# A change to a kernel

A Trainium2 kernel in raw Bass. Each change is traced through the code before it is run; then its result is given, and at the end why.

## The inputs

The reference program's inputs, by name, type and shape:

~~~text
dense_ctx: float32 [2048, 16]
ids: int32 [2048, 40]
tbl_0: float32 [1000, 32]
tbl_1: float32 [12500, 32]
tbl_2: float32 [1250, 32]
tbl_3: float32 [1250, 32]
tbl_4: float32 [12500, 32]
tbl_5: float32 [125000, 32]
tbl_6: float32 [125000, 32]
tbl_7: float32 [125000, 32]
tbl_8: float32 [12500, 32]
tbl_9: float32 [1250, 32]
tbl_10: float32 [1000, 32]
tbl_11: float32 [12500, 32]
tbl_12: float32 [12500, 32]
tbl_13: float32 [12500, 32]
tbl_14: float32 [125000, 32]
tbl_15: float32 [125000, 32]
tbl_16: float32 [1250, 32]
tbl_17: float32 [125000, 32]
tbl_18: float32 [12500, 32]
tbl_19: float32 [12500, 32]
tbl_20: float32 [12500, 32]
tbl_21: float32 [12500, 32]
tbl_22: float32 [1250, 32]
tbl_23: float32 [1250, 32]
tbl_24: float32 [1000, 32]
tbl_25: float32 [12500, 32]
tbl_26: float32 [12500, 32]
tbl_27: float32 [1250, 32]
tbl_28: float32 [1250, 32]
tbl_29: float32 [12500, 32]
tbl_30: float32 [1000, 32]
tbl_31: float32 [12500, 32]
tbl_32: float32 [12500, 32]
tbl_33: float32 [12500, 32]
tbl_34: float32 [1000, 32]
tbl_35: float32 [12500, 32]
tbl_36: float32 [1250, 32]
tbl_37: float32 [1250, 32]
tbl_38: float32 [1000, 32]
tbl_39: float32 [1000, 32]
W_top1: float32 [796, 512]
b_top1: float32 [512]
W_top2: float32 [512, 256]
b_top2: float32 [256]
W_top3: float32 [256, 1]
L0_rec_bilinear_matrices: float32 [780, 32, 32]
~~~

## The kernel

This version passes the check below. Lines that stand in the diff are not repeated here, as marked.

~~~python
import numpy as np
import concourse.bass as bass
import concourse.mybir as mybir
from contextlib import ExitStack
F32 = mybir.dt.float32
F16 = mybir.dt.float16
BF16 = mybir.dt.bfloat16
I32 = mybir.dt.int32
ALU = mybir.AluOpType
ACT = mybir.ActivationFunctionType
P = 128
FIELDS, DIM = 40, 32
BATCH, DENSE = 2048, 16
H1, H2 = 512, 256
CF = P // DIM
CHUNKS = FIELDS // CF
PAIRS = FIELDS * (FIELDS - 1) // 2
ROWS = [256, 512, 512, 512, 256]
OFF = [sum(ROWS[:o]) for o in range(len(ROWS))]
BLOCKS = len(ROWS)
NB = max(ROWS)
SUBS = NB // P
assert sum(ROWS) == BATCH
CHUNK_OF_STEP = [CHUNKS - 1 - c for c in range(CHUNKS)]
UNITS = [(a, J) for a in CHUNK_OF_STEP for J in range(CHUNKS - 1, a - 1, -1)]
NU = len(UNITS)
FIRST_UNIT = [UNITS.index((a, CHUNKS - 1)) for a in CHUNK_OF_STEP]
UPT = 8
ZT = (NU + UPT - 1) // UPT
DENSE_SLOT = UPT - 1
assert NU % UPT == UPT - 1 and DENSE == CF * CF
def slot_runs():
    runs = []
    for t in range(ZT):
        ks = range(t * UPT, min(NU, (t + 1) * UPT))
        for a in CHUNK_OF_STEP:
            js = [UNITS[k][1] for k in ks if UNITS[k][0] == a]
            if js:
                first = min(k for k in ks if UNITS[k][0] == a) - t * UPT
                runs.append((t, a, min(js), max(js), first))
    return runs
RUNS = slot_runs()
SLOT = {(a, J): slot + J - lo for _, a, lo, hi, slot in RUNS for J in range(lo, hi + 1)}
def rows_of(k):
    a, J = UNITS[k]
    return range(CF - 1) if a == J else range(CF)
def half_rows(ks, h):
    return [r for r in range(2 * h, 2 * h + 2) if any(r in rows_of(k) for k in ks)]
CYCLES, FIRST_CYCLE = [], []
for _o in range(BLOCKS):
    _k = 0
    FIRST_CYCLE.append(len(CYCLES))
    while _k < NU:
        _ks = [_k]
        while (len(_ks) * ROWS[_o] < NB and _ks[-1] + 1 < NU and (_ks[-1] + 1) % UPT
               and UNITS[_ks[-1] + 1][0] == UNITS[_k][0]):
            _ks.append(_ks[-1] + 1)
        CYCLES.append((_o, _ks))
        _k += len(_ks)
G = len(CYCLES)
FIRST_CYCLE.append(G)
CYCLE_OF = {(o, k): g for g, (o, ks) in enumerate(CYCLES) for k in ks}
def pair(i, j):
    return i * (FIELDS - 1) - i * (i - 1) // 2 + (j - i - 1)
W_WIDTH = [P * (CHUNKS - a) for a in CHUNK_OF_STEP]
W_START = [sum(W_WIDTH[:c]) for c in range(CHUNKS)]
W_COLS = sum(W_WIDTH)
W1_LOADS = []
for _t, _a, _lo, _hi, _slot in RUNS:
    for _i in range(CF * _a, CF * _a + CF):
        _j = max(CF * _lo, _i + 1)
        if _j < CF * _hi + CF:
            W1_LOADS.append((_t, DIM * (_i - CF * _a) + CF * _slot + _j - CF * _lo, pair(_i, _j), CF * _hi + CF - _j))
for _r in range(CF):
# ... lines 75 to 98 stand in the diff
        _cycles = max(1, _share * _n // (NU - 2)) if _job else _share * _n // (NU - 2)
        if _job:
            place(_job, _parts, FIRST_CYCLE[_o] + _at, _cycles)
        _at += _cycles
    assert _at <= _n
for _j in range(RESULTS):
    JOBS.append(("mlp", BLOCKS - 1, _j))
JOB = {job: n for n, job in enumerate(JOBS)}
# ... lines 107 to 131 stand in the diff
            return ctx.enter_context(nc.sbuf_tensor(name, shape, dt))
        def ps(name, shape):
            return ctx.enter_context(nc.psum_tensor(name, shape, F32))
        def sem(name):
            return ctx.enter_context(nc.semaphore(name))
        NL = len(LOOKED)
# ... lines 138 to 144 stand in the diff
        ones = sb("ones", [KP, ONES, CF, NB], BF16)
        rows = sb("rows", [P, R_SLOTS, SUBS, CF, DIM])
# ... lines 147 to 155 stand in the diff
        W3 = sb("W3", [P, H2 // P])
        b1 = sb("b1", [P, H1 // P])
        b2 = sb("b2", [P, H2 // P])
# ... lines 159 to 164 stand in the diff
        idx_rows = nc.dram_tensor("idx_rows", (NL, BATCH), F16).ap()
        U = ps("U", [P, 2 * U_SLOTS, NB])
        bank_z = ps("bank_z", [P, NB])
        misc = ps("misc", [P, NB])
        ids_loaded = sem("ids_loaded")
        W_zeroed, stage_zeroed, W1_zeroed = sem("W_zeroed"), sem("stage_zeroed"), sem("W1_zeroed")
# ... lines 171 to 181 stand in the diff
        turned, turn_kept = sem("turned"), sem("turn_kept")
        W_landed = [sem(f"W_landed{c}") for c in range(CHUNKS)]
        mlp_loaded = sem("mlp_loaded")
        U_made, multiplied, summed = sem("U_made"), sem("multiplied"), sem("summed")
        z_kept = sem("z_kept")
        mlp_full, misc_kept = sem("mlp_full"), sem("misc_kept")
        y_stored = sem("y_stored")
# ... lines 189 to 196 stand in the diff
        @block.sync
        def _(sp):
            sp.dma_start(idx[:], ids.rearrange("(t p) f -> p t f", p=P)).then_inc(ids_loaded, 16)
            def load_W(c):
                for r in range(CF):
                    i = CF * CHUNK_OF_STEP[c] + r
                    if i < FIELDS - 1:
                        sp.dma_start(W[r * DIM:(r + 1) * DIM, W_START[c] + (r + 1) * DIM:W_START[c] + W_WIDTH[c]
                                       ].rearrange("d (j e) -> d j e", e=DIM),
# ... lines 206 to 220 stand in the diff
                for t in range(ROWS[o] // P):
                    sp.dma_start(dense[:, t, :, CF * DENSE_SLOT:],
                                 dense_ctx[OFF[o] + t * P:OFF[o] + t * P + P, :].rearrange("p (r s) -> p r s", s=CF)
                                 ).then_inc(dense_loaded, 16)
            def store_y(o):
                sp.wait_ge(misc_kept, JOB[("mlp", o, RESULTS - 1)] + 1)
# ... lines 227 to 248 stand in the diff
            sp.dma_start(W2[:], W_top2.rearrange("(m p) n -> p m n", p=P)).then_inc(mlp_loaded, 16)
            with nc.allow_non_contiguous_dma(reason="biases and output column, a few values"):
# ... lines 251 to 265 stand in the diff
        def _(pool):
            nc.gpsimd.memset(ident[:], 0.0).then_inc(ident_made, 1)
            nc.gpsimd.iota(row_of_i[:], pattern=[[1, KC]], base=0, channel_multiplier=KC).then_inc(row_of_made, 1)
            pool.wait_ge(ident_made, 1)
            nc.gpsimd.affine_select(out=ident[:], in_=ident[:], compare_op=ALU.not_equal, fill=1.0, base=0,
                                    pattern=[[-1, P]], channel_multiplier=1).then_inc(ident_made, 1)
            pool.wait_ge(ids_loaded, 16)
# ... lines 273 to 279 stand in the diff
                            out=rows[:, n % R_SLOTS, t, f, :], out_offset=None, in_=tables[field][:, :],
                            in_offset=bass.IndirectOffsetOnAxis(
                                ap=idx[:, OFF[o] // P + t, field:field + 1], axis=0),
# ... lines 283 to 294 stand in the diff
                if at >= Z_SLOTS:
                    before = (at - Z_SLOTS) // ZT
                    act.wait_ge(mlp_full, before * RESULTS + H1 // P)
                nc.scalar.activation(z[:, at % Z_SLOTS, 0:ROWS[o]], bank_z[:, 0:ROWS[o]], ACT.Copy
                                     ).then_inc(z_kept, 1)
            def keep_turn(o, c):
                n, N = TURN[(o, c)], ROWS[o]
                at = 2 * (U_USE[("turn", o, c)] % U_SLOTS)
# ... lines 303 to 322 stand in the diff
                act.wait_ge(mlp_full, o * RESULTS + j + 1)
                if j < H1 // P:
                    done = nc.scalar.activation(h1[:, j, 0:N], bank[:, 0:N], ACT.Relu, bias=b1[:, j:j + 1])
                elif j < RESULTS - 1:
                    m = j - H1 // P
                    done = nc.scalar.activation(h2[:, m, 0:N], bank[:, 0:N], ACT.Relu, bias=b2[:, m:m + 1])
                else:
                    if o:
                        act.wait_ge(y_stored, o * 16)
# ... lines 332 to 342 stand in the diff
                    if ks[-1] % UPT == UPT - 1 or ks[-1] == NU - 1:
# ... lines 344 to 349 stand in the diff
                            keep_look(o, j)
                        else:
                            keep_mlp(o, j, misc)
                for o, c in TURN_AT[g]:
                    keep_turn(o, c)
            for j in range(RESULTS):
# ... lines 356 to 394 stand in the diff
                N, R = ROWS[o], len(half_rows(ks, h))
                at = 2 * (U_USE[("half", g, h)] % U_SLOTS)
                if 2 * g + h >= P_SLOTS:
                    dve.wait_ge(summed, (2 * g + h - P_SLOTS) // 2 + 1)
                dve.wait_ge(U_made, 2 * g + h + 1)
                slots = [x_slot(o, UNITS[k][1]) for k in ks]
                m = 0
                while m < len(ks):
                    n = 1
                    while m + n < len(ks) and slots[m + n] == slots[m] + n:
                        n += 1
                    last = nc.vector.tensor_tensor(
                        prod[:, (2 * g + h) % P_SLOTS, 0:R, m * N:(m + n) * N].rearrange("p r (m n) -> p r m n", m=n),
                        U[:, at:at + R, m * N:(m + n) * N].rearrange("p r (m n) -> p r m n", m=n),
# ... lines 409 to 442 stand in the diff
                last.then_inc(ones_used, 1)
            def wait_U(user):
                n = U_USE[user]
                if n >= U_SLOTS:
                    prior = U_USERS[n - U_SLOTS]
                    if prior[0] == "half":
                        pe.wait_ge(multiplied, 2 * prior[1] + prior[2] + 1)
                    else:
                        pe.wait_ge(turn_kept, TURN[prior[1:]] + 1)
                return 2 * (n % U_SLOTS)
            def turn(o, c):
                n = TURN[(o, c)]
# ... lines 455 to 461 stand in the diff
                last.then_inc(turned, 1)
            def project(g):
                o, ks = CYCLES[g]
# ... lines 465 to 474 stand in the diff
                second = wait_U(("half", g, 1))
                for h, at in enumerate((first, second)):
                    for m, k in enumerate(ks):
                        at_W = W_START[c] + (UNITS[k][1] - a) * P
                        for r in half_rows(ks, h):
                            last = nc.tensor.matmul(U[:, at + r % 2, m * N:(m + 1) * N],
                                                    W[r * DIM:(r + 1) * DIM, at_W:at_W + P],
                                                    x_T[r * DIM:(r + 1) * DIM, x_slot(o, a), 0:N],
                                                    start=True, stop=True, skip_group_check=True)
                    last.then_inc(U_made, 1)
# ... lines 485 to 491 stand in the diff
                    slot = SLOT[UNITS[k]]
                    sel = select[:, CF * (UPT - 1 - slot):CF * (UPT - 1 - slot) + DIM]
                    for r in rows_of(k):
                        users = [q for q in range(t * UPT, min(NU, t * UPT + UPT)) if r in rows_of(q)]
                        last = nc.tensor.matmul(bank_z[r * DIM:(r + 1) * DIM, 0:N], sel,
                                                prod[:, (2 * g + r // 2) % P_SLOTS, r % 2, m * N:(m + 1) * N],
                                                start=(k == users[0]), stop=(k == users[-1] and t < ZT - 1),
                                                skip_group_check=True)
                if ks[-1] == NU - 1:
                    pe.wait_ge(dense_loaded, 16 * sum(ROWS[:o + 1]) // P)
                    for h in range(N // P):
                        for r in range(CF):
                            last = nc.tensor.matmul(bank_z[r * DIM:(r + 1) * DIM, h * P:(h + 1) * P],
                                                    dense[:, h, r, :], ident[:], start=False, stop=True,
                                                    skip_group_check=True)
                last.then_inc(summed, 1)
            def mlp(o, j, t, bank):
                N, depth = ROWS[o], MLP_DEPTH[j]
                if o == 0 and j == 0 and t == 0:
                    pe.wait_ge(mlp_loaded, 16 * MLP_LOADS)
                if j == 0:
                    pe.wait_ge(z_kept, o * ZT + t + 1)
                for q in range(CF if j < RESULTS - 1 else 1):
                    if j < H1 // P:
                        lhs = W1[:, t, j * P + q * DIM:j * P + (q + 1) * DIM]
                        rhs = z[:, (o * ZT + t) % Z_SLOTS, 0:N]
                    elif j < RESULTS - 1:
                        m = j - H1 // P
                        lhs = W2[:, t, m * P + q * DIM:m * P + (q + 1) * DIM]
                        rhs = h1[:, t, 0:N]
                    else:
                        lhs, rhs = W3[:, t:t + 1], h2[:, t, 0:N]
                    res = bank[q * DIM:(q + 1) * DIM, 0:N] if j < RESULTS - 1 else bank[0:1, 0:N]
                    last = nc.tensor.matmul(res, lhs, rhs, start=(t == 0), stop=(t == depth - 1),
                                            skip_group_check=True)
                if t == depth - 1:
# ... lines 528 to 539 stand in the diff
                    project(g + 1)
                if g >= 1:
                    sum_up(g - 1)
                for kind, o, j, i in MISC_AT[g]:
                    if kind == "look":
                        look(o, j, i)
                    else:
                        if i == 0:
                            pe.wait_ge(misc_kept, JOB[(kind, o, j)])
                        mlp(o, j, i, misc)
                for o, c in TURN_AT[g]:
                    turn(o, c)
            sum_up(G - 1)
            o, n = BLOCKS - 1, JOB[("mlp", BLOCKS - 1, 0)]
            pe.wait_ge(misc_kept, n)
            for t in range(ZT):
                for j in range(H1 // P):
                    mlp(o, j, t, misc if j == 0 else U[:, j - 1, :])
            for t in range(H1 // P):
                pe.wait_ge(misc_kept, n + t + 1)
                for j in (4, 5):
                    mlp(o, j, t, U[:, j - 1, :])
            for t in range(H2 // P):
                pe.wait_ge(misc_kept, n + 4 + t + 1)
                mlp(o, 6, t, U[:, 5, :])
def kernel(**inputs):
    import concourse.bacc as bacc
    from concourse.bass_utils import run_bass_kernel_spmd
    nc = bacc.Bacc("TRN2", target_bir_lowering=False, num_devices=1)
    arrays, args = {}, {}
    for name, value in inputs.items():
        a = np.ascontiguousarray(value)
        arrays["in_" + name] = a
        args[name] = nc.dram_tensor("in_" + name, a.shape, mybir.dt.from_np(a.dtype), kind="ExternalInput").ap()
    out = nc.dram_tensor("out_y", (BATCH, 1), F32, kind="ExternalOutput").ap()
    dlrm_tower(nc, args["dense_ctx"], args["ids"], [args[f"tbl_{f}"] for f in range(FIELDS)], args["W_top1"],
               args["b_top1"], args["W_top2"], args["b_top2"], args["W_top3"], args["L0_rec_bilinear_matrices"], out)
    r = run_bass_kernel_spmd(nc, [arrays], core_ids=[0])
    return r.results[0]["out_y"]
~~~

## The check

Each version is built for the chip and then run in the instruction-level simulator with its race detector on. The run must end, and the outputs must be finite and agree with the reference within bounds. A version can fail by a data race, a semaphore race, a deadlock, NaN or inf, wrong values, a read of memory that it has not written, or a refusal by the build. The simulator fills memory that was never written with NaN and refuses most reads of bytes that still belong to an earlier tile. The race detector takes semaphore waits and drains, with what follows from them, as order. Queue order serves between TensorE's matmuls and transposes, except in the row-tile case below; on another engine it does not order a compute instruction's write after an earlier compute instruction's read, whatever the distance. It also counts as data races, when nothing orders them, two engines on one PSUM bank and 32-partition quadrant, reads included; two matmuls from different row tiles of one tiling mode into one bank and quadrant; and two Pool instructions in which different Q7 cores both read or both write the same 16 partitions, the cores being counted from each operand's start partition. A wait on an engine's compute instruction covers its earlier compute instructions. Most reads of SBUF or PSUM bytes last written under another tensor's name are refused, padding included.

## Change 1, to the kernel above

~~~diff
--- before.py
+++ after.py
@@ -75,24 +75,47 @@
     W1_LOADS.append((ZT - 1, DIM * _r + CF * DENSE_SLOT, PAIRS + CF * _r, CF))
 MLP_LOADS = len(W1_LOADS) + 4
 KC, KP = 10, 125
-LOOKED = [36, 37, 38, 39, 0, 2, 3]
-GROUPS = [(9, [36, 37, 38, 39]), (0, [0, 2, 3])]
-VOCAB = {36: 1250, 37: 1250, 38: 1000, 39: 1000, 0: 1000, 2: 1250, 3: 1250}
-GATHERED = [[f for f in range(CF) if CF * a + f not in LOOKED] for a in CHUNK_OF_STEP]
-GROUP_OF_STEP = {CHUNK_OF_STEP.index(a): q for q, (a, _) in enumerate(GROUPS)}
+GROUPS = [[36, 37, 38, 39], [0, 9, 2, 3], [28, 30, 34, 27], [16, 24, 22, 23]]
+LOOKED = [f for fs in GROUPS for f in fs]
+VOCAB = {0: 1000, 24: 1000, 30: 1000, 34: 1000, 38: 1000, 39: 1000, 2: 1250, 3: 1250, 9: 1250, 16: 1250,
+         22: 1250, 23: 1250, 27: 1250, 28: 1250, 36: 1250, 37: 1250}
+LOOKS = [[2, 3, 1]] + [[0, 2, 3, 1] if o <= 1 else [0, 1] for o in range(1, BLOCKS)]
+LOOKED_IN = [[f for q in LOOKS[o] for f in GROUPS[q]] for o in range(BLOCKS)]
+GATHERED = [[[f for f in range(CF) if CF * a + f not in LOOKED_IN[o]] for a in CHUNK_OF_STEP] for o in range(BLOCKS)]
+def runs(places):
+    found = []
+    for p in places:
+        if found and p == found[-1][1] + 1:
+            found[-1][1] = p
+        else:
+            found.append([p, p])
+    return found
+def looked_runs(q):
+    found = []
+    for s, field in enumerate(GROUPS[q]):
+        J, f = divmod(field, CF)
+        if found and found[-1][0] == J and found[-1][1] + found[-1][3] == f:
+            found[-1][3] += 1
+        else:
+            found.append([J, f, s, 1])
+    return found
 MLP_DEPTH = [ZT] * (H1 // P) + [H1 // P] * (H2 // P) + [H2 // P]
 RESULTS = len(MLP_DEPTH)
-JOBS = [("look", 0, 0)]
+JOBS = [("look", 0, q) for q in LOOKS[0][:2]]
 MISC_AT = {g: [] for g in range(-1, G)}
 def place(job, parts, first, cycles):
     JOBS.append(job)
     for i in range(parts):
         MISC_AT[first + i * cycles // parts].append(job + (i,))
 def shares(o):
-    found = [(("mlp", o - 1, j), ZT, 7) for j in range(H1 // P)] if o else [(None, 0, 28)]
-    found.append((("look", o, 1), KC, 8))
-    found += [(("mlp", o - 1, j), MLP_DEPTH[j], w) for j, w in ((4, 4), (5, 4), (6, 1))] if o else [(None, 0, 9)]
-    return found + ([(("look", o + 1, 0), KC, 8)] if o + 1 < BLOCKS else [])
+    wide = o + 1 < BLOCKS and 2 in LOOKS[o + 1]
+    if o:
+        found = [(("mlp", o - 1, j), ZT, 5 if wide else 6) for j in range(H1 // P)]
+        found[2:2] = [(("look", o, 1), KC, 7 if wide else 6)]
+        found += [(("mlp", o - 1, j), MLP_DEPTH[j], w) for j, w in ((4, 3), (5, 3), (6, 1))]
+    else:
+        found = [(None, 0, 10), (("look", o, 1), KC, 9), (None, 0, 5)]
+    return found + ([(("look", o + 1, q), KC, 6 if wide else 8) for q in LOOKS[o + 1][:-1]] if o + 1 < BLOCKS else [])
 for _o in range(BLOCKS):
     _at, _n = 0, FIRST_CYCLE[_o + 1] - FIRST_CYCLE[_o] - 1
     for _job, _parts, _share in shares(_o):
@@ -107,25 +130,25 @@
 JOB_PARTS = {job: KC if job[0] == "look" else MLP_DEPTH[job[2]] for job in JOBS}
 LOOK_ORDER = [job[1:] for job in JOBS if job[0] == "look"]
 LOOK_PART = {(o, q, k): n * KC + k for n, (o, q) in enumerate(LOOK_ORDER) for k in range(KC)}
-TURN_AT = {g: [] for g in range(-1, G)}
+TURN_AT = {g: [] for g in range(-2, G)}
 for _o in range(BLOCKS):
     for _c in range(CHUNKS):
-        if GATHERED[_c]:
-            TURN_AT[max(-1, CYCLE_OF[(_o, FIRST_UNIT[_c])] - (3 if _o else 2))].append((_o, _c))
-TURNS = [t for g in range(-1, G) for t in TURN_AT[g]]
+        if GATHERED[_o][_c]:
+            TURN_AT[max(-2, CYCLE_OF[(_o, FIRST_UNIT[_c])] - (3 if _o else 2))].append((_o, _c))
+TURNS = [t for g in range(-2, G) for t in TURN_AT[g]]
 TURN = {t: n for n, t in enumerate(TURNS)}
 U_SLOTS = 3
-U_USERS = []
+U_USERS = [("turn",) + t for t in TURN_AT[-2]]
 for _g in range(-1, G):
     if _g + 1 < G:
         U_USERS += [("half", _g + 1, 0), ("half", _g + 1, 1)]
     U_USERS += [("turn",) + t for t in TURN_AT[_g]]
 U_USE = {user: n for n, user in enumerate(U_USERS)}
-X_SLOTS, R_SLOTS, P_SLOTS, Z_SLOTS, ONES = 13, 12, 6, 10, 4
+X_SLOTS, R_SLOTS, P_SLOTS, Z_SLOTS, ONES = 13, 6, 6, 10, 4
 def x_slot(o, J):
     return (o * CHUNKS + CHUNK_OF_STEP.index(J)) % X_SLOTS
 def turned_with(slot, n):
-    return sum((ROWS[o] // P) * len(GATHERED[c]) for o, c in TURNS[:n + 1] if TURN[(o, c)] % R_SLOTS == slot)
+    return sum((ROWS[o] // P) * len(GATHERED[o][c]) for o, c in TURNS[:n + 1] if TURN[(o, c)] % R_SLOTS == slot)
 def dlrm_tower(nc, dense_ctx, ids, tables, W_top1, b_top1, W_top2, b_top2, W_top3, bil, out):
     with ExitStack() as ctx:
         def sb(name, shape, dt=F32):
@@ -138,7 +161,7 @@
         idx = sb("idx", [P, BATCH // P, FIELDS], I32)
         idx_f = sb("idx_f", [P, BATCH // P, NL])
         idx_T = sb("idx_T", [NL, BATCH], F16)
-        idx_wide = [sb(f"idx_wide{q}", [KP, len(fs), NB], F16) for q, (_, fs) in enumerate(GROUPS)]
+        idx_wide = sb("idx_wide", [KP, 2, CF, NB], F16)
         row_of = sb("row_of", [P, KC])
         row_of_i = sb("row_of_i", [P, KC], I32)
         tabs = sb("tabs", [P, NL, 3, KC * DIM], BF16)
@@ -147,9 +170,6 @@
         x_T = sb("x_T", [P, X_SLOTS, NB])
         W = sb("W", [P, W_COLS])
         prod = sb("prod", [P, P_SLOTS, 2, NB])
-        stage = prod[:].rearrange("p s r n -> p (s r n)")[:, 0:NL * KC * DIM].rearrange("p (f n) -> p f n", f=NL)
-        rest = prod[:].rearrange("p s r n -> p (s r n)")[:, NL * KC * DIM:2 * NL * KC * DIM].rearrange(
-            "p (f n) -> p f n", f=NL)
         z = sb("z", [P, Z_SLOTS, NB])
         W1 = sb("W1", [P, ZT, H1])
         W2 = sb("W2", [P, H1 // P, H2])
@@ -159,6 +179,10 @@
         h1 = sb("h1", [P, H1 // P, NB])
         h2 = sb("h2", [P, H2 // P, NB])
         y = sb("y", [1, NB])
+        whole = [z[:, ZT:], h1[:], prod[:, 0:P_SLOTS // 2], prod[:, P_SLOTS // 2:]]
+        flat = [whole[0].rearrange("p s n -> p (s n)"), whole[1].rearrange("p s n -> p (s n)"),
+                whole[2].rearrange("p s r n -> p (s r n)"), whole[3].rearrange("p s r n -> p (s r n)")]
+        stage = [part[:, 0:CF * KC * DIM].rearrange("p (f n) -> p f n", f=CF) for part in flat]
         dense = sb("dense", [P, SUBS, CF, DIM])
         ident = sb("ident", [P, P])
         select = sb("select", [P, 2 * DIM - CF])
@@ -171,11 +195,10 @@
         dense_zeroed, select_zeroed, constants = sem("dense_zeroed"), sem("select_zeroed"), sem("constants")
         ident_made, row_of_made = sem("ident_made"), sem("row_of_made")
         tabs_landed = [sem(f"tabs_landed{q}") for q in range(len(GROUPS))]
-        hi_split, rest_made, mid_split, mid_rest_made, low_split = (
-            sem("hi_split"), sem("rest_made"), sem("mid_split"), sem("mid_rest_made"), sem("low_split"))
+        hi_split, rest_made, mid_split, low_split = sem("hi_split"), sem("rest_made"), sem("mid_split"), sem("low_split")
         idx_f_made, idx_T_full, idx_T_made = sem("idx_f_made"), sem("idx_T_full"), sem("idx_T_made")
-        idx_stored = sem("idx_stored")
-        wide_landed = [sem(f"wide_landed{q}") for q in range(len(GROUPS))]
+        first_stored, idx_stored = sem("first_stored"), sem("idx_stored")
+        wide_landed = [sem(f"wide_landed{s}") for s in range(2)]
         row_of_f_made = sem("row_of_f_made")
         ones_made, ones_used = sem("ones_made"), sem("ones_used")
         gathered = [sem(f"gathered{s}") for s in range(R_SLOTS)]
@@ -189,8 +212,10 @@
         dense_loaded = sem("dense_loaded")
         block = ctx.enter_context(nc.Block())
         def group_cols(q):
-            at = LOOKED.index(GROUPS[q][1][0])
-            return slice(at, at + len(GROUPS[q][1]))
+            return slice(CF * q, CF * q + CF)
+        split_order = LOOKS[0] + [0]
+        def look_bank(o, q):
+            return bank_z if (o, q) == (0, LOOKS[0][1]) else misc
         def last_use(n):
             o, c = divmod(n, CHUNKS)
             return 2 * (CYCLE_OF[(o, UNITS.index((0, CHUNK_OF_STEP[c])))] + 1)
@@ -206,15 +231,18 @@
                                      bil[pair(i, i + 1):pair(i, FIELDS - 1) + 1].rearrange("j d e -> d j e")
                                      ).then_inc(W_landed[c], 16)
             def load_tabs(q):
-                for f in GROUPS[q][1]:
-                    sp.dma_start(stage[0:VOCAB[f] // KC, LOOKED.index(f), :],
+                for s, f in enumerate(GROUPS[q]):
+                    sp.dma_start(stage[q][0:VOCAB[f] // KC, s, :],
                                  tables[f].rearrange("(p k) d -> p (k d)", k=KC)).then_inc(tabs_landed[q], 16)
-            def load_wide(o, q):
-                if o:
-                    sp.wait_ge(ones_made, (LOOK_ORDER.index((o - 1, q)) + 1) * KC)
-                sp.dma_start(idx_wide[q][:, :, 0:ROWS[o]],
+            def load_wide(n):
+                o, q = LOOK_ORDER[n]
+                if n >= 2:
+                    sp.wait_ge(ones_made, (n - 1) * KC)
+                if o == 1:
+                    sp.wait_ge(idx_stored, 16)
+                sp.dma_start(idx_wide[:, n % 2, :, 0:ROWS[o]],
                              idx_rows[group_cols(q), OFF[o]:OFF[o] + ROWS[o]].partition_broadcast(KP)
-                             ).then_inc(wide_landed[q], 16)
+                             ).then_inc(wide_landed[n % 2], 16)
             def load_dense(o):
                 if o:
                     sp.wait_ge(summed, FIRST_CYCLE[o])
@@ -227,22 +255,31 @@
                 sp.dma_start(out[OFF[o]:OFF[o] + ROWS[o], :].rearrange("n o -> o n"), y[0:1, 0:ROWS[o]]
                              ).then_inc(y_stored, 16)
             sp.wait_ge(stage_zeroed, 1)
-            load_tabs(0)
+            load_tabs(2)
+            load_tabs(3)
             sp.wait_ge(W_zeroed, 1)
             load_W(0)
+            sp.wait_ge(idx_T_made, 1)
+            sp.dma_start(idx_rows[:, 0:ROWS[0]], idx_T[:, 0:ROWS[0]]).then_inc(first_stored, 16)
             load_W(1)
-            sp.wait_ge(idx_T_made, 1)
-            sp.dma_start(idx_rows[:, :], idx_T[:]).then_inc(idx_stored, 16)
+            sp.wait_ge(first_stored, 16)
+            load_wide(0)
+            load_wide(1)
             load_W(2)
-            sp.wait_ge(idx_stored, 16)
-            load_wide(0, 0)
-            load_wide(0, 1)
             load_W(3)
+            sp.wait_ge(idx_T_made, 2)
+            sp.dma_start(idx_rows[:, ROWS[0]:], idx_T[:, ROWS[0]:]).then_inc(idx_stored, 16)
+            load_W(4)
+            load_wide(2)
+            load_wide(3)
+            sp.wait_ge(stage_zeroed, 2)
             load_tabs(1)
+            load_W(5)
+            load_tabs(0)
+            for c in range(6, CHUNKS):
+                load_W(c)
             sp.wait_ge(dense_zeroed, 1)
             load_dense(0)
-            for c in range(4, CHUNKS):
-                load_W(c)
             sp.wait_ge(W1_zeroed, 1)
             for t, row, at, n in W1_LOADS:
                 sp.dma_start(W1[row:row + n, t, :], W_top1[at:at + n, :]).then_inc(mlp_loaded, 16)
@@ -251,15 +288,16 @@
                 sp.dma_start(W3[:], W_top3.rearrange("(m p) o -> p (m o)", p=P)).then_inc(mlp_loaded, 16)
                 sp.dma_start(b1[:], b_top1.rearrange("(m p) -> p m", p=P)).then_inc(mlp_loaded, 16)
                 sp.dma_start(b2[:], b_top2.rearrange("(m p) -> p m", p=P)).then_inc(mlp_loaded, 16)
-            load_wide(1, 0)
-            load_wide(1, 1)
+            for n in range(4, LOOK_ORDER.index((1, 1)) + 1):
+                load_wide(n)
             for o in range(1, BLOCKS):
-                if o + 1 < BLOCKS:
-                    load_wide(o + 1, 0)
                 load_dense(o)
-                if o + 1 < BLOCKS:
-                    load_wide(o + 1, 1)
+                loads = [n for n, (b, _) in enumerate(LOOK_ORDER) if b == o + 1]
+                for n in loads[:2]:
+                    load_wide(n)
                 store_y(o - 1)
+                for n in loads[2:]:
+                    load_wide(n)
             store_y(BLOCKS - 1)
             sp.wait_ge(y_stored, 16 * BLOCKS)
         @block.gpsimd
@@ -273,7 +311,7 @@
             for n, (o, c) in enumerate(TURNS):
                 if n >= R_SLOTS:
                     pool.wait_ge(turned, n - R_SLOTS + 1)
-                for f in GATHERED[c]:
+                for f in GATHERED[o][c]:
                     field = CF * CHUNK_OF_STEP[c] + f
                     for t in range(ROWS[o] // P):
                         nc.gpsimd.indirect_dma_start(
@@ -283,12 +321,12 @@
                         ).then_inc(gathered[n % R_SLOTS], 16)
         @block.scalar
         def _(act):
-            def split_tabs(q):
-                cols = group_cols(q)
-                act.wait_ge(tabs_landed[q], 16 * len(GROUPS[q][1]))
-                nc.scalar.activation(tabs[:, cols, 0, :], stage[:, cols, :], ACT.Copy).then_inc(hi_split, 1)
-                act.wait_ge(rest_made, q + 1)
-                nc.scalar.activation(tabs[:, cols, 1, :], rest[:, cols, :], ACT.Copy).then_inc(mid_split, 1)
+            def split_hi(q):
+                act.wait_ge(tabs_landed[q], 16 * CF)
+                nc.scalar.activation(tabs[0:KP, group_cols(q), 0, :], stage[q][0:KP], ACT.Copy).then_inc(hi_split, 1)
+            def split_mid(q):
+                act.wait_ge(rest_made, split_order.index(q) + 1)
+                nc.scalar.activation(tabs[0:KP, group_cols(q), 1, :], stage[q][0:KP], ACT.Copy).then_inc(mid_split, 1)
             def keep_z(o, t):
                 act.wait_ge(summed, CYCLE_OF[(o, min(NU, t * UPT + UPT) - 1)] + 1)
                 at = o * ZT + t
@@ -303,20 +341,20 @@
                 if o * CHUNKS + c >= X_SLOTS:
                     act.wait_ge(multiplied, last_use(o * CHUNKS + c - X_SLOTS))
                 act.wait_ge(turned, n + 1)
-                lo, hi = DIM * GATHERED[c][0], DIM * GATHERED[c][-1] + DIM
-                nc.scalar.activation(x_T[lo:hi, x_slot(o, CHUNK_OF_STEP[c]), 0:N], U[lo:hi, at, 0:N], ACT.Copy
-                                     ).then_inc(turn_kept, 1)
+                for first, end in runs(GATHERED[o][c]):
+                    lo, hi = DIM * first, DIM * end + DIM
+                    last = nc.scalar.activation(x_T[lo:hi, x_slot(o, CHUNK_OF_STEP[c]), 0:N], U[lo:hi, at, 0:N],
+                                                ACT.Copy)
+                last.then_inc(turn_kept, 1)
             def keep_look(o, q):
-                N, (J, fs) = ROWS[o], GROUPS[q]
-                n = o * CHUNKS + CHUNK_OF_STEP.index(J)
-                if n >= X_SLOTS:
-                    act.wait_ge(multiplied, last_use(n - X_SLOTS))
+                N, bank = ROWS[o], look_bank(o, q)
                 act.wait_ge(ones_used, LOOK_PART[(o, q, KC - 1)] + 1)
-                if q == 1:
-                    nc.scalar.activation(x_T[0:DIM, x_slot(o, J), 0:N], misc[0:DIM, 0:N], ACT.Copy)
-                    last = nc.scalar.activation(x_T[2 * DIM:, x_slot(o, J), 0:N], misc[2 * DIM:, 0:N], ACT.Copy)
-                else:
-                    last = nc.scalar.activation(x_T[:, x_slot(o, J), 0:N], misc[:, 0:N], ACT.Copy)
+                for J, f, s, count in looked_runs(q):
+                    n = o * CHUNKS + CHUNK_OF_STEP.index(J)
+                    if n >= X_SLOTS:
+                        act.wait_ge(multiplied, last_use(n - X_SLOTS))
+                    last = nc.scalar.activation(x_T[f * DIM:(f + count) * DIM, x_slot(o, J), 0:N],
+                                                bank[s * DIM:(s + count) * DIM, 0:N], ACT.Copy)
                 last.then_inc(misc_kept, 1)
             def keep_mlp(o, j, bank):
                 N = ROWS[o]
@@ -332,11 +370,19 @@
                     done = nc.scalar.activation(y[0:1, 0:N], bank[0:1, 0:N], ACT.Copy)
                 done.then_inc(misc_kept, 1)
             act.wait_ge(idx_T_full, 1)
-            nc.scalar.activation(idx_T[:], U[0:NL, 0:BATCH // NB, :].rearrange("p b n -> p (b n)"), ACT.Copy
-                                 ).then_inc(idx_T_made, 1)
-            split_tabs(0)
-            keep_look(0, 0)
-            split_tabs(1)
+            nc.scalar.activation(idx_T[:, 0:ROWS[0]], misc[0:NL, 0:ROWS[0]], ACT.Copy).then_inc(idx_T_made, 1)
+            for q in LOOKS[0][:2]:
+                split_hi(q)
+            for q in LOOKS[0][:2]:
+                split_mid(q)
+            act.wait_ge(idx_T_full, 2)
+            nc.scalar.activation(idx_T[:, ROWS[0]:], U[0:NL, 2:, :].rearrange("p b n -> p (b n)")[:, 0:BATCH - ROWS[0]],
+                                 ACT.Copy).then_inc(idx_T_made, 1)
+            for o, c in TURN_AT[-2]:
+                keep_turn(o, c)
+            for q in LOOKS[0][:2]:
+                keep_look(0, q)
+            split_at = {1: (split_hi, 1), 4: (split_mid, 1), 6: (split_hi, 0), 9: (split_mid, 0)}
             for g in range(-1, G + 1):
                 if g >= 1:
                     o, ks = CYCLES[g - 1]
@@ -344,6 +390,9 @@
                         keep_z(o, ks[-1] // UPT)
                 if g == G:
                     break
+                if g in split_at:
+                    split, q = split_at[g]
+                    split(q)
                 for kind, o, j, i in MISC_AT[g]:
                     if i == JOB_PARTS[(kind, o, j)] - 1:
                         if kind == "look":
@@ -356,39 +405,48 @@
                 keep_mlp(BLOCKS - 1, j, misc if j == 0 else U[:, j - 1, :])
         @block.vector
         def _(dve):
-            nc.vector.memset(stage[:], 0.0).then_inc(stage_zeroed, 1)
+            for q in LOOKS[0][:2]:
+                for s, f in enumerate(GROUPS[q]):
+                    if VOCAB[f] < KC * KP:
+                        zero = nc.vector.memset(stage[q][3 * DIM:, s, :], 0.0)
+            zero.then_inc(stage_zeroed, 1)
             for c in range(CHUNKS):
                 zero = nc.vector.memset(W[:, W_START[c]:W_START[c] + P], 0.0)
             zero.then_inc(W_zeroed, 1)
             dve.wait_ge(ids_loaded, 16)
-            nc.vector.tensor_copy(idx_f[:, :, 0:4], idx[:, :, 36:40])
-            nc.vector.tensor_copy(idx_f[:, :, 4:5], idx[:, :, 0:1])
-            nc.vector.tensor_copy(idx_f[:, :, 5:7], idx[:, :, 2:4]).then_inc(idx_f_made, 1)
+            nc.vector.tensor_copy(idx_f[:, :, 8:10], idx[:, :, 28:31:2])
+            nc.vector.tensor_copy(idx_f[:, :, 10:11], idx[:, :, 34:35])
+            nc.vector.tensor_copy(idx_f[:, :, 11:12], idx[:, :, 27:28])
+            nc.vector.tensor_copy(idx_f[:, :, 12:14], idx[:, :, 16:25:8])
+            nc.vector.tensor_copy(idx_f[:, :, 14:16], idx[:, :, 22:24])
+            nc.vector.tensor_copy(idx_f[:, :, 4:6], idx[:, :, 0:10:9])
+            nc.vector.tensor_copy(idx_f[:, :, 6:8], idx[:, :, 2:4])
+            nc.vector.tensor_copy(idx_f[:, :, 0:4], idx[:, :, 36:40]).then_inc(idx_f_made, 1)
             dve.wait_ge(row_of_made, 1)
             nc.vector.tensor_copy(row_of[:], row_of_i[:]).then_inc(row_of_f_made, 1)
+            nc.vector.memset(select[:], 0.0).then_inc(select_zeroed, 1)
             nc.vector.memset(dense[:], 0.0).then_inc(dense_zeroed, 1)
-            nc.vector.memset(select[:], 0.0).then_inc(select_zeroed, 1)
             dve.wait_ge(select_zeroed, 1)
             for s in range(CF):
                 at = CF * (UPT - 1) + s
                 last = nc.vector.memset(select[s * DIM:(s + 1) * DIM, at:at + 1], 1.0)
             last.then_inc(constants, 1)
-            def split_tabs(q):
-                cols = group_cols(q)
-                dve.wait_ge(hi_split, q + 1)
-                nc.vector.tensor_tensor(rest[:, cols, :], stage[:, cols, :], tabs[:, cols, 0, :], ALU.subtract
+            nc.vector.memset(W1[:], 0.0).then_inc(W1_zeroed, 1)
+            def split_rest(q):
+                dve.wait_ge(hi_split, split_order.index(q) + 1)
+                nc.vector.tensor_tensor(stage[q][0:KP], stage[q][0:KP], tabs[0:KP, group_cols(q), 0, :], ALU.subtract
                                         ).then_inc(rest_made, 1)
-                dve.wait_ge(mid_split, q + 1)
-                nc.vector.tensor_tensor(tabs[:, cols, 2, :], rest[:, cols, :], tabs[:, cols, 1, :], ALU.subtract
-                                        ).then_inc(low_split, 1)
+            def split_low(q):
+                dve.wait_ge(mid_split, split_order.index(q) + 1)
+                nc.vector.tensor_tensor(tabs[0:KP, group_cols(q), 2, :], stage[q][0:KP],
+                                        tabs[0:KP, group_cols(q), 1, :], ALU.subtract).then_inc(low_split, 1)
             def one_hot(o, q, k):
-                N, fs = ROWS[o], GROUPS[q][1]
-                n = LOOK_PART[(o, q, k)]
+                N, n, w = ROWS[o], LOOK_PART[(o, q, k)], LOOK_ORDER.index((o, q))
                 if k == 0:
-                    dve.wait_ge(wide_landed[q], 16 * (o + 1))
+                    dve.wait_ge(wide_landed[w % 2], 16 * (w // 2 + 1))
                 if n >= ONES:
                     dve.wait_ge(ones_used, n - ONES + 1)
-                nc.vector.tensor_scalar(ones[:, n % ONES, 0:len(fs), 0:N], idx_wide[q][:, :, 0:N],
+                nc.vector.tensor_scalar(ones[:, n % ONES, :, 0:N], idx_wide[:, w % 2, :, 0:N],
                                         row_of[0:KP, k:k + 1], None, ALU.is_equal).then_inc(ones_made, 1)
             def multiply(g, h):
                 o, ks = CYCLES[g]
@@ -409,34 +467,46 @@
                         x_T[:, slots[m]:slots[m] + n, 0:N].unsqueeze(1).to_broadcast([P, R, n, N]), ALU.mult)
                     m += n
                 last.then_inc(multiplied, 1)
-            split_tabs(0)
+            for q in (1, 0):
+                for s, f in enumerate(GROUPS[q]):
+                    if VOCAB[f] < KC * KP:
+                        zero = nc.vector.memset(stage[q][3 * DIM:, s, :], 0.0)
+            zero.then_inc(stage_zeroed, 1)
+            for q in LOOKS[0][:2]:
+                split_rest(q)
+            for q in LOOKS[0][:2]:
+                split_low(q)
             dve.wait_ge(row_of_f_made, 1)
-            for k in range(KC):
-                one_hot(0, 0, k)
-            nc.vector.memset(W1[:], 0.0).then_inc(W1_zeroed, 1)
-            split_tabs(1)
-            dve.wait_ge(low_split, len(GROUPS))
+            for q in LOOKS[0][:2]:
+                for k in range(KC):
+                    one_hot(0, q, k)
+            dve.wait_ge(low_split, 2)
+            split_at = {2: (split_rest, 1), 5: (split_low, 1), 7: (split_rest, 0), 10: (split_low, 0)}
             for g in range(G):
                 multiply(g, 0)
                 multiply(g, 1)
+                if g in split_at:
+                    split, q = split_at[g]
+                    split(q)
                 for kind, o, q, k in MISC_AT.get(g + 1, []):
                     if kind == "look":
                         one_hot(o, q, k)
         @block.tensor
         def _(pe):
             def look(o, q, k):
-                N, (J, fs) = ROWS[o], GROUPS[q]
+                N, bank = ROWS[o], look_bank(o, q)
                 n, job = LOOK_PART[(o, q, k)], JOB[("look", o, q)]
-                if k == 0 and job:
+                if k == 0 and job >= 2:
                     pe.wait_ge(misc_kept, job)
                 if o == 0 and k == 0:
-                    pe.wait_ge(low_split, q + 1)
+                    pe.wait_ge(low_split, split_order.index(q) + 1)
+                if o == 1 and k == 0 and q == 0:
+                    pe.wait_ge(low_split, len(split_order))
                 pe.wait_ge(ones_made, n + 1)
                 for part in range(3):
-                    for s, field in enumerate(fs):
-                        f = field - CF * J
-                        last = nc.tensor.matmul(misc[f * DIM:(f + 1) * DIM, 0:N],
-                                                tabs[0:KP, LOOKED.index(field), part, k * DIM:(k + 1) * DIM],
+                    for s in range(CF):
+                        last = nc.tensor.matmul(bank[s * DIM:(s + 1) * DIM, 0:N],
+                                                tabs[0:KP, CF * q + s, part, k * DIM:(k + 1) * DIM],
                                                 ones[:, n % ONES, s, 0:N],
                                                 start=(k == 0 and part == 0), stop=(k == KC - 1 and part == 2),
                                                 skip_group_check=True)
@@ -455,7 +525,7 @@
                 at = wait_U(("turn", o, c))
                 pe.wait_ge(gathered[n % R_SLOTS], 16 * turned_with(n % R_SLOTS, n))
                 for t in range(ROWS[o] // P):
-                    for f in GATHERED[c]:
+                    for f in GATHERED[o][c]:
                         last = nc.tensor.matmul(U[f * DIM:(f + 1) * DIM, at, t * P:(t + 1) * P],
                                                 rows[:, n % R_SLOTS, t, f, :], ident[:], start=True, stop=True,
                                                 skip_group_check=True)
@@ -465,10 +535,11 @@
                 N, a = ROWS[o], UNITS[ks[0]][0]
                 c = CHUNK_OF_STEP.index(a)
                 if ks[0] == FIRST_UNIT[c]:
-                    if GATHERED[c]:
+                    if GATHERED[o][c]:
                         pe.wait_ge(turn_kept, TURN[(o, c)] + 1)
-                    if c in GROUP_OF_STEP:
-                        pe.wait_ge(misc_kept, JOB[("look", o, GROUP_OF_STEP[c])] + 1)
+                    for q in LOOKS[o]:
+                        if any(f // CF == a for f in GROUPS[q]):
+                            pe.wait_ge(misc_kept, JOB[("look", o, q)] + 1)
                     if o == 0:
                         pe.wait_ge(W_landed[c], 16 * (CF if c else CF - 1))
                 first = wait_U(("half", g, 0))
@@ -485,7 +556,9 @@
             def sum_up(g):
                 o, ks = CYCLES[g]
                 N, t = ROWS[o], ks[0] // UPT
-                if ks[0] % UPT == 0 and g:
+                if g == 0:
+                    pe.wait_ge(misc_kept, JOB[("look", 0, LOOKS[0][1])] + 1)
+                elif ks[0] % UPT == 0:
                     pe.wait_ge(z_kept, o * ZT + t)
                 pe.wait_ge(multiplied, 2 * g + 2)
                 for m, k in enumerate(ks):
@@ -528,12 +601,22 @@
                     last.then_inc(mlp_full, 1)
             pe.wait_ge(ident_made, 2)
             pe.wait_ge(idx_f_made, 1)
-            for t in range(BATCH // P):
-                last = nc.tensor.matmul(U[0:NL, t // SUBS, t % SUBS * P:(t % SUBS + 1) * P], idx_f[:, t, :], ident[:],
+            first = ROWS[0] // P
+            for t in range(first):
+                last = nc.tensor.matmul(misc[0:NL, t * P:(t + 1) * P], idx_f[:, t, :], ident[:], start=True, stop=True,
+                                        skip_group_check=True)
+            last.then_inc(idx_T_full, 1)
+            for t in range(first, BATCH // P):
+                at, row = (t - first) % SUBS, 2 + (t - first) // SUBS
+                last = nc.tensor.matmul(U[0:NL, row, at * P:(at + 1) * P], idx_f[:, t, :], ident[:],
                                         start=True, stop=True, skip_group_check=True)
             last.then_inc(idx_T_full, 1)
-            for k in range(KC):
-                look(0, 0, k)
+            for o, c in TURN_AT[-2]:
+                turn(o, c)
+            for q in LOOKS[0][:2]:
+                for k in range(KC):
+                    look(0, q, k)
+            pe.wait_ge(idx_T_made, 2)
             pe.wait_ge(constants, 1)
             for g in range(-1, G):
                 if g + 1 < G:
~~~

### Trace

1. The diff, hunk by hunk.
   - Groups: four groups of four fields, `LOOKS` per block, `GATHERED` per block, new `shares`, and two look jobs ahead of the loop.
   - Turns: `TURN_AT` starts at -2, `U_USERS` starts with its turns, and `R_SLOTS` goes from 12 to 6.
   - Buffers: one `idx_wide` with two slots. `stage` becomes views of `z[:, 7:]`, `h1` and the two halves of `prod`; `rest` is gone.
   - Semaphores: `first_stored` is new, `wide_landed` is per slot, `mid_rest_made` is gone.
   - SP: new load order, and `idx_rows` is stored in two parts.
   - Pool: gathers by `GATHERED[o][c]`.
   - ACT: `split_hi`/`split_mid`, `keep_turn` by runs, `keep_look` by runs with a per-run slot wait, and splits at g = 1, 4, 6, 9.
   - DVE: partial stage memsets, strided id copies, an in-place rest, and splits at g = 2, 5, 7, 10.
   - PE: look (0,3) goes to `bank_z`, the others to `misc`; id transposes go to `misc` and U rows 2 to 5.

2. Stage views. One group needs 4*10*32 = 1280 floats. The views hold 1536 (z slots 7 to 9), 2048 (h1), 3072 and 3072. A table of 1000 rows fills partitions 0..99, and the memset from partition 96 is ordered before that load by `stage_zeroed`. A table of 1250 rows fills 0..124. All split reads stop at `KP` = 125, so every byte read is written under the same tensor name. Closed.

3. Is the in-place rest ordered? `split_rest` waits `hi_split`, `split_mid` waits `rest_made`, and `split_low` waits `mid_split`, which carries the DVE write back to DVE. Split order is [2,3,1,0] on both engines. The first multiply overwrites `prod` only after `dve.wait_ge(low_split, 2)`, which covers ACT's and DVE's own reads. Closed.

4. Startup PSUM. Ids for the first 256 rows go to `misc`. The other 14 tiles go to U rows 2..5. The turn at -2 is (0,0) alone, since unit 1 lies in cycle 1, giving -1. It takes `U_USE` 0, rows 0 and 1. Project(0) takes rows 2 to 5 after `pe.wait_ge(idx_T_made, 2)`. Look (0,2) writes `misc` after `low_split` 1, which follows ACT's id copy through `hi_split`. Look (0,3) uses `bank_z`, and `sum_up(0)` waits `misc_kept` 2. Closed.

5. Job placement in block 0, with ROWS 256. The cycles are [0], [1,2], [3,4], [5], [6,7], [8,9], [10,11], [12,13], [14], [15], [16,17], [18,19], [20], [21,22], [23], [24,25], [26,27], [28,29], [30,31], [32,33], [34,35], [36,37], [38,39], [40,41], [42,43], [44], [45,46], [47], [48,49], [50,51], [52,53], [54]. That is 32, so `_n` = 31. `shares(0)` has weights 10, 9, 5, 6, 6, 6. With `_share * 31 // 53` these give 5, 5, 2, 3, 3, 3 cycles.
   - look (0,1): 5..9
   - look (1,0): 12..14
   - look (1,2): 15..17
   - look (1,3): 18..20

   `JOB` numbers are (0,2)=0, (0,3)=1, (0,1)=2, (1,0)=3, (1,2)=4, (1,3)=5.

6. Do the late splits hang? Look (0,1) starts at PE g=5 and waits `low_split` 3, from DVE g=5. That needs `mid_split` 3 from ACT g=4, `rest_made` 3 from DVE g=2, and `hi_split` 3 from ACT g=1. SP sends `load_tabs(1)` after `load_wide(3)`, whose `ones_made` 20 comes from DVE's one-hots before its loop. Group 0 finishes at DVE g=10, before look (1,0) at g=12. Closed.

7. `idx_wide` slots. Load n waits `ones_made` (n-1)*10, so the reader n-2 has finished. `wide_landed[w % 2]` reaches 16*(w//2+1) for use w. Load 3 is (1,0) and waits `idx_stored`. Closed.

8. Can the slot wait in `keep_look` be met? `looked_runs(2)` gives 28 (J=7), 30 (J=7), 34 (J=8) and 27 (J=6). For block 1, n = 10 + step: J=7 gives 12 and J=8 gives 11, both without a wait. J=6 is step 3, so n = 13. As `X_SLOTS` = 13, the line `act.wait_ge(multiplied, last_use(n - X_SLOTS))` runs with `last_use(0)`.

9. `last_use(0)` is `2 * (CYCLE_OF[(0, UNITS.index((0, 9)))] + 1)`. Units of a=0 begin at 45 with J=9, and unit 45 lies in cycle 26. The wait is for `multiplied` 54, the second half of cycle 26. The wait itself is right for data safety: slot 0 holds block 0's chunk 9 until then.

10. Where does ACT stand? Part i=9 of look (1,2) is at 15 + 27//10 = 17, so ACT calls `keep_look(1, 2)` at g=17 and stops before its `misc_kept` increment. `misc_kept` is then 4: looks (0,2), (0,3), (0,1), (1,0). No mlp job runs in block 0.

11. Can PE carry on to cycle 26 without ACT? At PE g=18 it issues project(19) and sum_up(17), then reaches look (1,3,0). There `if k == 0 and job >= 2: pe.wait_ge(misc_kept, job)` asks for 5. Only `keep_look(1, 2)` gives the fifth increment. PE stops, with project(19) the last projection.

12. DVE then has U for cycles up to 19. `multiply(20, 0)` waits `U_made` 41, while 20 projected cycles give 40. So `multiplied` is at most 40, below 54. ACT waits on DVE, DVE on PE, PE on ACT. No timing changes these counts: each wait sits in a fixed position on an in-order queue.

13. Did the earlier schedule meet this? Its only ahead-of-block look was group 0 in chunk 9, with n = 10 for block 1, below 13. Its chunk 0 look came inside its own block. The new early looks are what bring n = 13 into block 0.

14. Remaining places. `R_SLOTS` 6: Pool waits `turned` n-5 before reusing a slot, and `turned_with` counts with the per-block lists. Closed. `keep_turn` gets runs such as [1,2,3] for chunk 4, an ACT access from partition 32 over 96 partitions. The Trainium skill lists start alignment and a partition step for such operands but does not say whether that span is refused, so this stays an unsettled build risk. The z view of stage is last read at DVE g=10, and slot 7 is first written in block 1 after `summed`. Closed.

15. Weighing. The cycle in steps 8 to 12 follows from printed lines on every schedule: ACT at `multiplied` 54, PE at `misc_kept` 5, DVE at `U_made` 41 or earlier. No earlier race was found in the startup. The wide ACT partition span could be refused at build, but nothing printed settles it. The forecast is a hang in block 0, near cycles 17 to 20.

Verdict before the run: it deadlocks (chance of passing: 4 in 100).

### Result

The version was refused by the build.

~~~text
AssertionError: Activation input 0 (U) accesses 64 partitions starting at partition 32; an SBUF/PSUM operand of a non-DMA instruction must start at partition 0 (up to 128 partitions), 64 (up to 64) or 32 or 96 (up to 32)
  line 658, in kernel: dlrm_tower(nc, args["dense_ctx"], args["ids"], [args[f"tbl_{f}"] for f in range(FIELDS)], args["W_top1"],
  line 322, in dlrm_tower: @block.scalar
  line 403, in _: keep_turn(o, c)
  line 346, in keep_turn: last = nc.scalar.activation(x_T[lo:hi, x_slot(o, CHUNK_OF_STEP[c]), 0:N], U[lo:hi, at, 0:N],
~~~

## Trying a fix

Step 14 left this open: `runs` merges block 0's chunk 6 fields [1, 2] into 64 partitions from 32, so runs starting at 1 must stop there. Steps 8 to 12 hold too: `keep_look(1, 2)` needs `multiplied` 54, so early looks must move beyond the projection of cycle 26.

~~~diff
--- before.py
+++ after.py
@@ -86,5 +86,5 @@
     found = []
     for p in places:
-        if found and p == found[-1][1] + 1:
+        if found and p == found[-1][1] + 1 and found[-1][0] != 1:
             found[-1][1] = p
         else:
@@ -115,5 +115,5 @@
         found += [(("mlp", o - 1, j), MLP_DEPTH[j], w) for j, w in ((4, 3), (5, 3), (6, 1))]
     else:
-        found = [(None, 0, 10), (("look", o, 1), KC, 9), (None, 0, 5)]
+        found = [(None, 0, 10), (("look", o, 1), KC, 9), (None, 0, 19)]
     return found + ([(("look", o + 1, q), KC, 6 if wide else 8) for q in LOOKS[o + 1][:-1]] if o + 1 < BLOCKS else [])
 for _o in range(BLOCKS):
~~~

Runs now start at 0, 64, or cover 32 partitions, all legal. The filler of 19 takes 11 cycles, so looks (1,0), (1,2), (1,3) occupy 21..23, 24..26, 27..29, ending at 30 of 31. ACT waits at g=26 and 29 for `multiplied` 54 and 56, whose projections PE issues at g=25 and 26 without those looks. Remaining risks are SBUF space, about 2 KB below the limit, and startup races that the build refusal hid. Chance of passing: 82 in 100.

The patched version passed the check.

The run confirms that both hunks together build and finish; neither was tested alone, and the patched version was not run on a chip. The fault is cured. "early looks must move beyond the projection of cycle 26" is too wide: look (1,0) has n = 10 and no slot wait, yet moves from 12..14 to 21..23. `looked_runs` still merges without a start test; its present groups are legal.

## Why change 1 failed

The deciding rule comes from the message: a compute operand from partition 32 or 96 may cover at most 32 partitions, and one from 64 at most 64. Before the change, turns copied whole chunks or, in chunk 0, only field 1. The old `keep_look` copied chunk 0 as `misc[0:DIM, 0:N]` and `misc[2 * DIM:, 0:N]`, because field 1 was gathered and not looked up; both pieces are legal under the rule.

The trace in hindsight. Step 14 found the run `[1,2,3]` for chunk 4 but left it as "an unsettled build risk", and missed the earlier `[1, 2]` in chunk 6. A refusal by the build comes before any hang, so step 15 ranked the two in the wrong order. A printed hint was that the old turns never exceeded 32 partitions from start 32.

The deadlock of steps 8 to 12 recounts correctly on the printed lines, but no run shows it: the failing version was never built, and the patched version changed both places at once.

To carry over. When a change makes an operand of a non-DMA instruction cover computed partition runs, list every run's start and length, for inputs and outputs alike, against the start rule in this message: 128 from 0, 64 from 64, 32 from 32 or 96. Rank a build refusal ahead of any hang found in the same version.
